# A change to a kernel

A Trainium2 kernel in raw Bass. Each change is traced through the code before it is run; then its result is given, and at the end why.

## The inputs

From the reference program:

~~~python
kernel_name = 'mk_conv_preact_d2_conv_nhwc768_r4_aff2fd'
~~~

The reference program's inputs, by name, type and shape:

~~~text
x: float32 [1, 16, 16, 192]
L0_conv_wq: float32 [192, 192]
L0_conv_bq: float32 [192]
L0_conv_wk: float32 [192, 192]
L0_conv_bk: float32 [192]
L0_conv_wv: float32 [192, 192]
L0_conv_bv: float32 [192]
L0_conv_wo: float32 [192, 192]
L0_conv_bo: float32 [192]
L0_conv_rel_pos_h: float32 [31, 16]
L0_conv_rel_pos_w: float32 [31, 16]
L1_conv_W_qkv: float32 [576, 192]
L1_conv_b_qkv: float32 [576]
L1_conv_A_q: float32 [4, 192]
L1_conv_B_q: float32 [192, 4]
L1_conv_A_v: float32 [4, 192]
L1_conv_B_v: float32 [192, 4]
L1_conv_rel_h: float32 [31, 16]
L1_conv_rel_w: float32 [31, 16]
L1_conv_W_proj: float32 [192, 192]
L1_conv_b_proj: float32 [192]
~~~

## The kernel

This version passes the check below.

~~~python
from contextlib import ExitStack
import concourse.bass as bass
from concourse import mybir
F32 = mybir.dt.float32
F32R = mybir.dt.float32r
ALU = mybir.AluOpType
ACT = mybir.ActivationFunctionType
AX = mybir.AxisListType
LAYERS = 2
P = 128
HW = 16
T = HW * HW
TT = T // P
C = 192
CH = 96
NC = C // CH
NH = 12
D = C // NH
G4 = 4
NG = NH // G4
PAIRS = NH // 2
GROUP = C // 32
R = 2 * HW - 1
RANK = 4
EPS = 1e-5
SCALE = [float(D) ** 0.5, float(D) ** -0.5]
LORA_SCALE = 1.0 / RANK
VW = 32
def attention_layers(nc, x, w_in0, w_out0, w_in1, w_out1, lora, rel, out):
    ctx = ExitStack()
    with ctx:
        def sb(name, shape, dt=F32):
            return ctx.enter_context(nc.sbuf_tensor(name, shape, dt))
        def sem(name):
            return ctx.enter_context(nc.semaphore(name))
        ident = sb("ident", [P, P])
        ident_r = sb("ident_r", [P, P], F32R)
        busy = sb("busy", [P, P], mybir.dt.bfloat16)
        group = sb("group", [CH, CH])
        member = sb("member", [CH, GROUP])
        warm = sb("warm", [1, 1])
        pow_exp = sb("pow_exp", [CH, NC])
        onehot = sb("onehot", [P, HW, HW])
        head_mask = sb("head_mask", [P, G4])
        pick_q = sb("pick_q", [P, G4, 64], F32R)
        pick_k = sb("pick_k", [P, G4, 64], F32R)
        pick_rh = sb("pick_rh", [P, G4, 64], F32R)
        pick_rl = sb("pick_rl", [P, G4, 64], F32R)
        win = [sb(f"win{l}", [CH + 1, NC, 3 * C]) for l in range(LAYERS)]
        wout = [sb(f"wout{l}", [P, 2, C]) for l in range(LAYERS)]
        lora_ab = sb("lora_ab", [RANK, 4, C])
        lora_rows = sb("lora_rows", [P, 4, C])
        rel_raw = sb("rel_raw", [P, LAYERS, 2 * R])
        rel_s = sb("rel_s", [P, LAYERS, 2, R])
        wide_hi = sb("wide_hi", [P, LAYERS, R], F32R)
        wide_lo = sb("wide_lo", [P, LAYERS, R], F32R)
        step = sb("step", [P, LAYERS, HW, HW])
        step_hi = sb("step_hi", [P, LAYERS, HW, HW], F32R)
        step_lo = sb("step_lo", [P, LAYERS, HW, HW], F32R)
        table_h = [sb(f"table_h{l}", [P, 2, HW, HW, G4], F32R) for l in range(LAYERS)]
        table_w = [sb(f"table_w{l}", [P, 2, R, G4], F32R) for l in range(LAYERS)]
        xt = [sb(f"xt{l}", [CH, NC, T]) for l in range(LAYERS)]
        stats = sb("stats", [CH, LAYERS, NC, 6])
        spread = sb("spread", [CH, NC, GROUP, 6])
        eps_records = sb("eps_records", [CH, NC, GROUP, 6])
        mv = sb("mv", [CH, LAYERS, NC, 2])
        rstd = sb("rstd", [CH, LAYERS, NC])
        xn = sb("xn", [CH + 1, NC, T])
        zq = sb("zq", [P, NG, T], F32R)
        zk = sb("zk", [P, NG, T], F32R)
        va = sb("va", [P, TT, NH, VW])
        rr_hi = sb("rr_hi", [P, NG, T], F32R)
        rr_lo = sb("rr_lo", [P, NG, T], F32R)
        qs = sb("qs", [P, NH, T], F32R)
        ks = sb("ks", [P, NH, T], F32R)
        nm = sb("nm", [P, PAIRS, 2, TT])
        nmhl = sb("nmhl", [P, PAIRS, 2, TT, 2], F32R)
        pt = sb("pt", [P, PAIRS, 2, TT, T])
        ot = sb("ot", [P, NG, T])
        rinv = sb("rinv", [P, NG, TT, G4])
        on = sb("on", [P, TT, C])
        ont = sb("ont", [P, 2, T])
        res = sb("res", [P, TT, C])
        ps = ctx.enter_context(nc.psum_tensor("ps", [P, 8, 512], F32))
        ld_x, ld_rel, ld_lora, stored = (sem(n) for n in ("ld_x", "ld_rel", "ld_lora", "stored"))
        ld_win = [sem(f"ld_win{l}") for l in range(LAYERS)]
        ld_wout = [sem(f"ld_wout{l}") for l in range(LAYERS)]
        zeroed, made_ident, made_group, made_ones, made_va, key_rows_sb = (sem(n) for n in (
            "zeroed", "made_ident", "made_group", "made_ones", "made_va", "key_rows_sb"))
        made_member, made_mask, made_pick = (sem(n) for n in ("made_member", "made_mask", "made_pick"))
        pick_zero, made_keys, made_ident_r, made_busy = (sem(n) for n in (
            "pick_zero", "made_keys", "made_ident_r", "made_busy"))
        (gn_ps, qk_ps, v_ps, rel_ps, k_ps, q_ps, r_ps, s_ps, st_ps, nmt_ps, o_ps, oq_ps, ont_ps,
         y_ps, lora_ps) = (sem(n) for n in (
            "gn_ps", "qk_ps", "v_ps", "rel_ps", "k_ps", "q_ps", "r_ps", "s_ps", "st_ps", "nmt_ps",
            "o_ps", "oq_ps", "ont_ps", "y_ps", "lora_ps"))
        (warmed, xt_sb, rels_sb, z_hi, rr_hi_sb, moved_act, nmt_sb, p_sb, ont_sb,
         ot_act, res_act) = (sem(n) for n in (
            "warmed", "xt_sb", "rels_sb", "z_hi", "rr_hi_sb", "moved_act", "nmt_sb", "p_sb",
            "ont_sb", "ot_act", "res_act"))
        (step_sb, parts_hi, parts_lo, wide_sb, pool_parts, tab_h, tab_w, bn, spread_sb, mv_sb, xn_sb, z_lo, v_sb, rr_lo_sb, moved_dve,
         max_sb, nm_hi, nm_lo, ot_sb, ri_sb, on_sb, wl_sb, res_dve) = (sem(n) for n in (
            "step_sb", "parts_hi", "parts_lo", "wide_sb", "pool_parts", "tab_h", "tab_w", "bn", "spread_sb", "mv_sb", "xn_sb", "z_lo", "v_sb",
            "rr_lo_sb", "moved_dve", "max_sb", "nm_hi", "nm_lo", "ot_sb", "ri_sb", "on_sb",
            "wl_sb", "res_dve"))
        rstd_sb = sem("rstd_sb")
        lora_zero, lora_sb = sem("lora_zero"), sem("lora_sb")
        X_BANK = [6, 7]
        GN_BANK = 4
        V_BANK = 3
        REL_BANK = 4
        K_BANK, Q_BANK, R_BANK = [1, 0, 0], [0, 1, 1], [2, 6, 2]
        S_BANK = [4, 5]
        ST_BANK = [6, 0]
        O_BANK, NM_BANK = [2, 2, 5], 3
        ONT_BANK = [3, 2]
        Y_BANK = 6
        LORA_BANK = [2, 3]
        ACT_MOVES = [("q", 0, 0), ("k", 0, 0), ("k", 1, 0), ("q", 1, 0), ("r", 0, 0), ("q", 1, 1),
                     ("r", 1, 0), ("r", 1, 1), ("k", 2, 0), ("k", 2, 1), ("q", 2, 0), ("r", 2, 0)]
        DVE_MOVES = [("q", 0, 1), ("k", 0, 1), ("k", 1, 1), ("r", 0, 1), ("q", 2, 1), ("r", 2, 1)]
        BUSY_AT_START = 33
        BUSY_BEFORE_RECORDS, BUSY_BEFORE_QK = [0, 8], [18, 2]
        ON_ROWS = [P, C - P]
        REL_ORDER = [(1, 0), (1, 1), (0, 0), (0, 1)]
        out_tokens = out.rearrange("b h w c -> (b h w) c").rearrange("(t p) c -> p t c", p=P)
        block = ctx.enter_context(nc.Block())
        @block.sync
        def _(sp):
            sp.dma_start(xt[0][:, :, :], x.rearrange("(k p) t -> p k t", p=CH)).then_inc(ld_x, 16)
            for l, (w_in, w_out) in enumerate(((w_in0, w_out0), (w_in1, w_out1))):
                for ic in range(NC):
                    sp.dma_start(win[l][0:CH, ic, :], w_in[ic * CH:(ic + 1) * CH, :]).then_inc(ld_win[l], 16)
                sp.dma_start(win[l][CH:CH + 1, 0, :], w_in[C:C + 1, :]).then_inc(ld_win[l], 16)
                if l == 0:
                    sp.dma_start(rel_raw[:, :, :], rel).then_inc(ld_rel, 16)
                    sp.dma_start(lora_ab[:, :, :], lora).then_inc(ld_lora, 16)
                sp.dma_start(wout[l][:, 0, :], w_out[0:P, :]).then_inc(ld_wout[l], 16)
                sp.dma_start(wout[l][0:C - P, 1, :], w_out[P:C, :]).then_inc(ld_wout[l], 16)
                sp.dma_start(wout[l][C - P:C - P + 1, 1, :], w_out[C:C + 1, :]).then_inc(ld_wout[l], 16)
            sp.wait_ge(res_act, 1)
            sp.wait_ge(res_dve, 1)
            sp.dma_start(out_tokens, res[:, :, :]).then_inc(stored, 16)
            sp.wait_ge(stored, 16)
        def by_heads(part, columns):
            return part.unsqueeze(2).to_broadcast([P, columns, G4])
        def head_columns(columns):
            return head_mask[:, :].unsqueeze(1).to_broadcast([P, columns, G4])
        def rel_src(which, half):
            v = ps[0:64, REL_BANK + 2 * which + half, 0:8 * NG * HW]
            if which == 0:
                return v.rearrange("p (h g w) -> p g h w", g=NG, w=HW)
            return v.rearrange("p (w g h) -> p g h w", g=NG, h=HW)
        def rel_dst(tile, which, half):
            v = tile[64 * which:64 * which + 64, :, :].rearrange("p g (h w) -> p g h w", w=HW)
            return v[:, :, 8 * half:8 * half + 8, :] if which == 0 else v[:, :, :, 8 * half:8 * half + 8]
        def chunk_rows(which, g):
            m = 64 * (g + NG * which)
            return ps[m % P:m % P + 64, m // P, 0:T]
        def move_args(l, move):
            kind, g, odd = move
            bank, tile, r, done = {"k": (K_BANK, ks, 0, k_ps), "q": (Q_BANK, qs, 0, q_ps),
                                   "r": (R_BANK, qs, 64, r_ps)}[kind]
            return (tile[r:r + 64, G4 * g + odd:G4 * g + odd + 3:2, :],
                    ps[64 * odd:64 * odd + 64, bank[g], :].rearrange("p (u t) -> p u t", t=T),
                    done, NG * l + g + 1)
        def key_onehots(n):
            return ks[64:P, 3 * n:3 * n + 3, :]
        onehots = onehot[64:P, :, :].rearrange("p a b -> p (a b)").unsqueeze(1).to_broadcast([64, 3, T])
        @block.gpsimd
        def _(pool):
            def inverse_deviation(l):
                pool.wait_ge(mv_sb, NC * l + NC)
                pool.tensor_tensor(rstd[:, l, :], mv[:, l, :, 1], pow_exp[:, :],
                                   ALU.pow).then_inc(rstd_sb, 1)
            pool.memset(ident[:, :], 0.0).then_inc(zeroed, 1)
            pool.wait_ge(zeroed, 1)
            pool.affine_select(out=ident[:, :], in_=ident[:, :], compare_op=ALU.not_equal, fill=1.0,
                               base=0, pattern=[[-1, P]], channel_multiplier=1).then_inc(made_ident, 1)
            pool.memset(group[:, :], 1.0).then_inc(zeroed, 1)
            pool.wait_ge(zeroed, 2)
            gv = group[:, :].rearrange("p (g k) -> p g k", k=GROUP)
            pool.affine_select(out=gv, in_=gv, compare_op=ALU.is_ge, fill=0.0, base=0,
                               pattern=[[-GROUP, CH // GROUP], [0, GROUP]],
                               channel_multiplier=1).then_inc(zeroed, 1)
            pool.wait_ge(zeroed, 3)
            pool.affine_select(out=gv, in_=gv, compare_op=ALU.is_ge, fill=0.0, base=GROUP - 1,
                               pattern=[[GROUP, CH // GROUP], [0, GROUP]],
                               channel_multiplier=-1).then_inc(made_group, 1)
            pool.memset(pow_exp[:, :], -0.5).then_inc(zeroed, 1)
            for n, (row, steps, first) in enumerate(((66, [-1, 0], 1), (81, [0, -1], 0),
                                                     (97, [-1, 0], 1), (112, [0, -1], 0))):
                pool.wait_ge(key_rows_sb, 2 + n)
                pool.affine_select(out=onehot[:, first:, :], in_=onehot[:, first:, :], compare_op=ALU.not_equal,
                                   fill=1.0, base=-row,
                                   pattern=[[steps[0], HW - first], [steps[1], HW]],
                                   channel_multiplier=1).then_inc(key_rows_sb, 1)
            inverse_deviation(0)
            pool.wait_ge(xn_sb, NC)
            def split_steps(l):
                pool.wait_ge(step_sb, 1)
                pool.tensor_copy(step_hi[:, l, :, :], step[:, l, :, :]).then_inc(pool_parts, 1)
                pool.tensor_copy(wide_hi[:, l, :], rel_s[:, l, 1, :]).then_inc(pool_parts, 1)
                pool.wait_ge(pool_parts, 2)
                pool.tensor_tensor(step_lo[:, l, :, :], step[:, l, :, :], step_hi[:, l, :, :].bitcast(F32),
                                   ALU.subtract).then_inc(pool_parts, 1)
                pool.tensor_tensor(wide_lo[:, l, :], rel_s[:, l, 1, :], wide_hi[:, l, :].bitcast(F32),
                                   ALU.subtract).then_inc(pool_parts, 1)
                pool.wait_ge(pool_parts, 4)
            def spread_steps(l, part):
                pool.tensor_tensor(table_h[l][:, part, :, :, :].rearrange("p i k j -> p (i k) j"),
                                   by_heads((step_hi, step_lo)[part][:, l, :, :].rearrange("p i k -> p (i k)").bitcast(F32),
                                            HW * HW),
                                   head_columns(HW * HW), ALU.mult).then_inc(tab_h, 1)
            def spread_wide(l, part):
                pool.tensor_tensor(table_w[l][:, part, :, :],
                                   by_heads((wide_hi, wide_lo)[part][:, l, :].bitcast(F32), R),
                                   head_columns(R), ALU.mult).then_inc(tab_w, 1)
            pool.wait_ge(made_mask, 1)
            pool.wait_ge(parts_hi, 1)
            spread_steps(0, 0)
            pool.wait_ge(parts_lo, 2)
            spread_steps(0, 1)
            pool.wait_ge(tab_h, 2)
            for n in range(2, 4):
                pool.tensor_copy(key_onehots(n), onehots).then_inc(made_keys, 1)
            pool.wait_ge(made_keys, 4)
            pool.memset(va[:, :, :, D:VW], 0.0).then_inc(zeroed, 1)
            pool.wait_ge(zeroed, 5)
            pool.memset(va[:, :, :, D:D + 1], 1.0).then_inc(made_va, 1)
            pool.wait_ge(made_va, 1)
            pool.memset(lora_rows[:, :, :], 0.0).then_inc(lora_zero, 1)
            pool.wait_ge(lora_zero, 1)
            pool.wait_ge(ld_lora, 16)
            pool.tensor_copy(lora_rows[0:RANK, :, :], lora_ab[:, :, :]).then_inc(lora_sb, 1)
            pool.wait_ge(lora_sb, 1)
            def split_maxima(l, p):
                pool.wait_ge(max_sb, NH * l + 2 * p + 2)
                pool.tensor_copy(nmhl[:, p, :, :, 0], nm[:, p, :, :]).then_inc(nm_hi, 1)
                pool.wait_ge(nm_hi, PAIRS * l + p + 1)
                pool.tensor_tensor(nmhl[:, p, :, :, 1], nm[:, p, :, :], nmhl[:, p, :, :, 0].bitcast(F32),
                                   ALU.subtract).then_inc(nm_lo, 1)
            for p in range(PAIRS):
                split_maxima(0, p)
            split_steps(1)
            for part in range(2):
                spread_wide(1, part)
                spread_steps(1, part)
            pool.wait_ge(tab_w, 4)
            pool.wait_ge(tab_h, 4)
            inverse_deviation(1)
            for p in range(PAIRS):
                split_maxima(1, p)
        @block.scalar
        def _(act):
            def copy(dst, src, scale=1.0):
                return act.activation(dst, src, ACT.Copy, scale=scale)
            def layer_input():
                for ic in range(NC):
                    act.wait_ge(bn, NC + ic + 1)
                    copy(xt[1][:, ic, :], ps[0:CH, X_BANK[ic], 0:T]).then_inc(xt_sb, 1)
            act.activation(warm[:, :], nc.const_aps.scalar_like(0.0, warm[:, :]), ACT.Exp).then_inc(warmed, 1)
            act.wait_ge(made_ident, 1)
            by_head = ident[:, :].rearrange("p (s j c) -> p j s c", s=2, j=G4)
            by_pos = ident[:, :].rearrange("p (k j) -> p j k", j=G4)
            copy(ident_r[:, :], ident[:, :]).then_inc(made_ident_r, 1)
            for n in range(2):
                copy(pick_k[:, :, :].rearrange("p j (s r c) -> p r j s c", s=2, r=2)[:, n],
                     by_head).then_inc(made_pick, 1)
            for n in range(2):
                copy(pick_q[:, :, :].rearrange("p j (r s c) -> p r j s c", s=2, r=2)[:, n],
                     by_head).then_inc(made_pick, 1)
            copy(pick_rh[:, :, 2:33], by_pos[:, :, 1:32]).then_inc(made_pick, 1)
            copy(pick_rl[:, :, 33:64], by_pos[:, :, 1:32]).then_inc(made_pick, 1)
            act.wait_ge(ld_rel, 16)
            for l in range(LAYERS):
                copy(rel_s[:, l, :, :].rearrange("p s r -> p (s r)"), rel_raw[:, l, :],
                     scale=1.0 / SCALE[l]).then_inc(rels_sb, 1)
            act.wait_ge(key_rows_sb, 6)
            copy(key_onehots(0), onehots).then_inc(made_keys, 1)
            act.wait_ge(step_sb, 1)
            copy(step_hi[:, 0, :, :], step[:, 0, :, :]).then_inc(parts_hi, 1)
            act.wait_ge(rels_sb, LAYERS)
            copy(wide_hi[:, 0, :], rel_s[:, 0, 1, :]).then_inc(parts_hi, 1)
            copy(key_onehots(1), onehots).then_inc(made_keys, 1)
            def move(l, n):
                dst, src, done, count = move_args(l, ACT_MOVES[n])
                act.wait_ge(done, count)
                copy(dst, src).then_inc(moved_act, 1)
            def max_rows(l, p):
                act.wait_ge(nmt_ps, PAIRS * l + p + 1)
                copy(qs[64:66, 2 * p:2 * p + 2, :], ps[0:2, NM_BANK, :].rearrange("p (a t) -> p a t", t=T)
                     ).then_inc(nmt_sb, 1)
            def probabilities(l, p):
                act.wait_ge(st_ps, PAIRS * l + p + 1)
                act.activation(pt[:, p, :, :, :].rearrange("p a k t -> p a (k t)"),
                               ps[:, ST_BANK[p % 2]:ST_BANK[p % 2] + 2, :], ACT.Exp,
                               scale=SCALE[l]).then_inc(p_sb, 1)
            for l in range(LAYERS):
                if l == 1:
                    layer_input()
                for which in range(2):
                    for g in range(NG):
                        act.wait_ge(qk_ps, 3 * l + (64 * (g + NG * which)) // P + 1)
                        copy((zq, zk)[which][0:64, g, :], chunk_rows(which, g)).then_inc(z_hi, 1)
                move(l, 0)
                for n, (which, half) in enumerate(REL_ORDER):
                    act.wait_ge(rel_ps, 4 * l + n + 1)
                    copy(rel_dst(rr_hi, which, half), rel_src(which, half)).then_inc(rr_hi_sb, 1)
                    if n == 0:
                        move(l, 1)
                for n in range(2, 10):
                    move(l, n)
                max_rows(l, 0)
                move(l, 10)
                max_rows(l, 1)
                probabilities(l, 0)
                move(l, 11)
                for p in range(1, PAIRS):
                    if p + 1 < PAIRS:
                        max_rows(l, p + 1)
                    probabilities(l, p)
                act.wait_ge(o_ps, NG * l + 3)
                copy(ot[:, 2, :], ps[:, O_BANK[2], 0:T]).then_inc(ot_act, 1)
                for kc in range(2):
                    act.wait_ge(ont_ps, 2 * l + kc + 1)
                    copy(ont[0:ON_ROWS[kc], kc, :],
                         ps[0:ON_ROWS[kc], ONT_BANK[kc], 0:T]).then_inc(ont_sb, 1)
            act.wait_ge(y_ps, NC + 1)
            copy(res[:, 0, :], ps[:, Y_BANK, 0:C]).then_inc(res_act, 1)
        @block.vector
        def _(dve):
            dve.memset(busy[:, :], 0.0).then_inc(made_busy, 1)
            dve.memset(xn[CH:CH + 1, 0, :], 1.0).then_inc(made_ones, 1)
            dve.memset(ont[C - P:C - P + 1, 1, :], 1.0).then_inc(made_ones, 1)
            dve.memset(onehot[:, :, :], 0.0).then_inc(key_rows_sb, 1)
            dve.memset(pick_rh[:, :, 0:2].bitcast(F32), 0.0).then_inc(pick_zero, 1)
            dve.memset(pick_rh[:, :, 33:64].bitcast(F32), 0.0).then_inc(pick_zero, 1)
            dve.memset(pick_rl[:, :, 0:33].bitcast(F32), 0.0).then_inc(pick_zero, 1)
            dve.wait_ge(key_rows_sb, 1)
            dve.memset(onehot[64:66, :, :], 1.0).then_inc(key_rows_sb, 1)
            dve.wait_ge(made_ident, 1)
            dve.tensor_reduce(head_mask[:, :], ident[:, :].rearrange("p (s j c) -> p j s c", s=2, j=G4),
                              AX.XY, ALU.add).then_inc(made_mask, 1)
            dve.tensor_reduce(member[:, :], ident[0:CH, 0:CH].rearrange("p (g k) -> p k g", k=GROUP),
                              AX.X, ALU.add).then_inc(made_member, 1)
            dve.memset(eps_records[:, :, :, :], 0.0).then_inc(made_member, 1)
            dve.wait_ge(made_member, 2)
            dve.tensor_scalar(eps_records[:, :, :, 2:6:3],
                              member[:, :].unsqueeze(1).unsqueeze(3).to_broadcast([CH, NC, GROUP, 2]),
                              EPS * T / 2, None, ALU.mult).then_inc(made_member, 1)
            def move(l, n):
                dst, src, done, count = move_args(l, DVE_MOVES[n])
                dve.wait_ge(done, count)
                dve.tensor_copy(dst, src).then_inc(moved_dve, 1)
            def normalise(l, g):
                dve.wait_ge(oq_ps, NG * l + g + 1)
                q = ps[:, O_BANK[g], T:2 * T].rearrange("p (t j d) -> p t j d", t=TT, j=G4)
                dve.reciprocal(rinv[:, g, :, :], q[:, :, :, D]).then_inc(ri_sb, 1)
                dve.wait_ge(ri_sb, NG * l + g + 1)
                dve.tensor_tensor(
                    on[:, :, 64 * g:64 * g + 64].rearrange("p t (j d) -> p t j d", d=D), q[:, :, :, 0:D],
                    rinv[:, g, :, :].unsqueeze(3).to_broadcast([P, TT, G4, D]), ALU.mult).then_inc(on_sb, 1)
            def maxima(l, p):
                for a in range(2):
                    dve.wait_ge(s_ps, NH * l + 2 * p + a + 1)
                    dve.tensor_reduce(nm[:, p, a, :], ps[:, S_BANK[a], :].rearrange("p (t k) -> p t k", k=T),
                                      AX.X, ALU.max, negate=True).then_inc(max_sb, 1)
            def out_columns(l, g):
                dve.wait_ge(o_ps, NG * l + g + 1)
                dve.tensor_copy(ot[:, g, :], ps[:, O_BANK[g], 0:T]).then_inc(ot_sb, 1)
            def values(l):
                dve.wait_ge(v_ps, l + 1)
                dve.tensor_copy(va[:, :, :, 0:D], ps[:, V_BANK, 0:TT * C].rearrange("p (t h d) -> p t h d", t=TT, d=D)
                                ).then_inc(v_sb, 1)
            def lora(s):
                dve.wait_ge(ld_win[1], 48)
                dve.wait_ge(lora_ps, s + 1)
                cols = win[1][0:CH, :, 2 * s * C:(2 * s + 1) * C]
                dve.scalar_tensor_tensor(
                    out=cols, in0=ps[0:CH, LORA_BANK[s], 0:2 * C].rearrange("p (k n) -> p k n", k=NC),
                    scalar=LORA_SCALE, in1=cols, op0=ALU.mult, op1=ALU.add).then_inc(wl_sb, 1)
            for l in range(LAYERS):
                for ic in range(NC):
                    if l == 0:
                        dve.wait_ge(ld_x, 16)
                        source = xt[0][:, ic, :]
                    else:
                        dve.wait_ge(y_ps, ic + 1)
                        source = ps[0:CH, X_BANK[ic], 0:T]
                    dve.bn_stats(stats[:, l, ic, :], source).then_inc(bn, 1)
                dve.wait_ge(bn, NC * l + NC)
                dve.tensor_tensor(spread[:, :, :, :],
                                  stats[:, l, :, :].unsqueeze(2).to_broadcast([CH, NC, GROUP, 6]),
                                  member[:, :].unsqueeze(1).unsqueeze(3).to_broadcast([CH, NC, GROUP, 6]),
                                  ALU.mult).then_inc(spread_sb, 1)
                dve.wait_ge(gn_ps, l + 1)
                for ic in range(NC):
                    dve.bn_aggr(mv[:, l, ic, :], ps[0:CH, GN_BANK, 6 * GROUP * ic:6 * GROUP * (ic + 1)]
                                ).then_inc(mv_sb, 1)
                if l == 0:
                    dve.wait_ge(rels_sb, LAYERS)
                    heights = rel_s[:, :, 0, :]
                    ahead = bass.AP(heights.tensor, heights.offset, [*heights.ap[0:2], [1, HW], [1, HW]])
                    dve.tensor_tensor(step[:, :, :, :], ahead,
                                      rel_s[:, :, 0, 0:HW].unsqueeze(3).to_broadcast([P, LAYERS, HW, HW]),
                                      ALU.subtract).then_inc(step_sb, 1)
                dve.wait_ge(mv_sb, NC * l + NC)
                if l == 1:
                    lora(0)
                    dve.wait_ge(xt_sb, NC)
                dve.wait_ge(rstd_sb, l + 1)
                for ic in range(NC):
                    dve.tensor_scalar(xn[0:CH, ic, :], xt[l][:, ic, :], mv[:, l, ic, 0:1],
                                      rstd[:, l, ic:ic + 1], ALU.subtract, ALU.mult).then_inc(xn_sb, 1)
                if l == 1:
                    lora(1)
                if l == 0:
                    dve.wait_ge(parts_hi, 2)
                    dve.tensor_tensor(wide_lo[:, 0, :], rel_s[:, 0, 1, :], wide_hi[:, 0, :].bitcast(F32),
                                      ALU.subtract).then_inc(parts_lo, 1)
                    dve.wait_ge(step_sb, 1)
                    dve.tensor_tensor(step_lo[:, 0, :, :], step[:, 0, :, :], step_hi[:, 0, :, :].bitcast(F32),
                                      ALU.subtract).then_inc(parts_lo, 1)
                    dve.wait_ge(made_mask, 1)
                    dve.wait_ge(parts_lo, 1)
                    for part, half in enumerate((wide_hi, wide_lo)):
                        dve.tensor_tensor(table_w[0][:, part, :, :], by_heads(half[:, 0, :].bitcast(F32), R),
                                          head_columns(R), ALU.mult).then_inc(tab_w, 1)
                for which in range(2):
                    for g in range(NG):
                        z = (zq, zk)[which]
                        dve.wait_ge(z_hi, 6 * l + NG * which + g + 1)
                        dve.tensor_tensor(z[64:P, g, :], chunk_rows(which, g), z[0:64, g, :].bitcast(F32),
                                          ALU.subtract).then_inc(z_lo, 1)
                move(l, 0)
                for n, (which, half) in enumerate(REL_ORDER):
                    dve.wait_ge(rr_hi_sb, 4 * l + n + 1)
                    dve.tensor_tensor(rel_dst(rr_lo, which, half), rel_src(which, half),
                                      rel_dst(rr_hi, which, half).bitcast(F32),
                                      ALU.subtract).then_inc(rr_lo_sb, 1)
                    if n == 0:
                        move(l, 1)
                move(l, 2)
                move(l, 3)
                values(l)
                maxima(l, 0)
                maxima(l, 1)
                move(l, 4)
                maxima(l, 2)
                maxima(l, 3)
                move(l, 5)
                for p in range(4, PAIRS):
                    maxima(l, p)
                out_columns(l, 0)
                normalise(l, 0)
                out_columns(l, 1)
                normalise(l, 1)
                normalise(l, 2)
            dve.wait_ge(y_ps, NC + 2)
            dve.tensor_copy(res[:, 1, :], ps[:, Y_BANK + 1, 0:C]).then_inc(res_dve, 1)
        @block.tensor
        def _(pe):
            mm = pe.matmul
            def keep_busy(n, bank=5):
                for _ in range(n):
                    mm(ps[:, bank, 0:P], busy[:, :], busy[:, :], start=True, stop=True)
            pe.wait_ge(made_busy, 1)
            keep_busy(BUSY_AT_START)
            def group_records(l):
                records = ps[0:CH, GN_BANK, 0:NC * GROUP * 6]
                pe.wait_ge(made_group, 1)
                pe.wait_ge(made_member, 3)
                mm(records, group[:, :], eps_records[:, :, :, :].rearrange("p i k s -> p (i k s)"),
                   start=True, stop=False)
                pe.wait_ge(spread_sb, l + 1)
                mm(records, group[:, :], spread[:, :, :, :].rearrange("p i k s -> p (i k s)"),
                   start=False, stop=True).then_inc(gn_ps, 1)
            def moved(l, *moves):
                for engine_moves, signal in ((ACT_MOVES, moved_act), (DVE_MOVES, moved_dve)):
                    last = max((engine_moves.index(m) + 1 for m in moves if m in engine_moves), default=0)
                    if last:
                        pe.wait_ge(signal, len(engine_moves) * l + last)
            def both(kind, g):
                return (kind, g, 0), (kind, g, 1)
            def key_rows(l, g):
                if g == 0:
                    pe.wait_ge(made_pick, 2)
                    pe.wait_ge(z_lo, 6 * l + NG + 1)
                elif g == 1:
                    pe.wait_ge(z_lo, 6 * l + NG + 2)
                    moved(l, *both("q", 0))
                else:
                    pe.wait_ge(z_lo, 6 * l + NG + 3)
                    moved(l, *both("k", 1))
                for u in range(2):
                    last = mm(ps[:, K_BANK[g], u * T:(u + 1) * T],
                              pick_k[:, 2 * u:2 * u + 2, :].rearrange("p j n -> p (j n)"), zk[:, g, :],
                              start=True, stop=True)
                last.then_inc(k_ps, 1)
            def query_rows(l, g):
                if g == 0:
                    pe.wait_ge(made_pick, 6)
                    pe.wait_ge(z_lo, 6 * l + 2)
                elif g == 1:
                    moved(l, *both("k", 0))
                else:
                    moved(l, *both("q", 1))
                for u in range(2):
                    last = mm(ps[:, Q_BANK[g], u * T:(u + 1) * T],
                              pick_q[:, 2 * u:2 * u + 2, :].rearrange("p j n -> p (j n)"), zq[:, g, :],
                              start=True, stop=True)
                last.then_inc(q_ps, 1)
            def relative_rows(l, g):
                if g == 0:
                    pe.wait_ge(pick_zero, 3)
                    pe.wait_ge(z_lo, 6 * l + 6)
                elif g == 1:
                    pe.wait_ge(rr_lo_sb, 4 * l + 2)
                else:
                    moved(l, *both("r", 0))
                for part, (pick, rr, split) in enumerate(((pick_rh, rr_hi, rr_hi_sb), (pick_rl, rr_lo, rr_lo_sb))):
                    pe.wait_ge(split, 4 * l + 4)
                    for u in range(2):
                        last = mm(ps[:, R_BANK[g], u * T:(u + 1) * T],
                                  pick[:, 2 * u:2 * u + 2, :].rearrange("p j n -> p (j n)"), rr[:, g, :],
                                  start=(part == 0 and u == 0), stop=(part == 1), skip_group_check=True)
                last.then_inc(r_ps, 1)
            def scores(l, p, heads=(0, 1)):
                if p == 0:
                    pe.wait_ge(made_keys, 4)
                    pe.wait_ge(rr_lo_sb, 4 * l + 4)
                moved(l, *both("k", p // 2), *both("q", p // 2), *both("r", p // 2))
                for a in heads:
                    if p >= 1:
                        pe.wait_ge(max_sb, NH * l + 2 * p + a - 1)
                    for t in range(TT):
                        last = mm(ps[:, S_BANK[a], t * T:(t + 1) * T],
                                  qs[:, 2 * p + a, t * P:(t + 1) * P], ks[:, 2 * p + a, :],
                                  start=True, stop=True)
                    last.then_inc(s_ps, 1)
            def turn_max(l, p):
                if p == 0:
                    pe.wait_ge(made_ident_r, 1)
                    pe.wait_ge(v_sb, l + 1)
                else:
                    pe.wait_ge(nmt_sb, PAIRS * l + p)
                pe.wait_ge(nm_lo, PAIRS * l + p + 1)
                for a in range(2):
                    for t in range(TT):
                        last = mm(ps[0:2, NM_BANK, a * T + t * P:a * T + (t + 1) * P], nmhl[:, p, a, t, :],
                                  ident_r[:, :], start=True, stop=True)
                last.then_inc(nmt_ps, 1)
            def scores_t(l, p):
                if p == 0:
                    moved(l, *both("r", 1))
                elif p == 1:
                    moved(l, *both("k", 2), *both("q", 2))
                else:
                    pe.wait_ge(p_sb, PAIRS * l + p - 1)
                pe.wait_ge(nmt_sb, PAIRS * l + p + 1)
                for a in range(2):
                    for t in range(TT):
                        last = mm(ps[:, ST_BANK[p % 2] + a, t * T:(t + 1) * T],
                                  ks[:, 2 * p + a, t * P:(t + 1) * P], qs[:, 2 * p + a, :],
                                  start=True, stop=True)
                last.then_inc(st_ps, 1)
            def probs_v(l, g):
                if g == 0:
                    moved(l, *both("r", 2))
                    pe.wait_ge(v_sb, l + 1)
                    pe.wait_ge(made_va, 1)
                elif g == 1:
                    pe.wait_ge(on_sb, NG * l + 1)
                else:
                    pe.wait_ge(max_sb, NH * l + NH)
                pe.wait_ge(p_sb, PAIRS * l + 2 * g + 2)
                for t in range(TT):
                    for j in range(G4):
                        last = mm(ps[32 * j:32 * j + 32, O_BANK[g], 0:T], va[:, t, G4 * g + j, :],
                                  pt[:, 2 * g + j // 2, j % 2, t, :], start=(t == 0), stop=(t == TT - 1))
                last.then_inc(o_ps, 1)
            def turn_out(l, g):
                if g < 2:
                    pe.wait_ge(ot_sb, 2 * l + g + 1)
                else:
                    pe.wait_ge(ot_act, l + 1)
                for t in range(TT):
                    last = pe.transpose(ps[:, O_BANK[g], T + t * P:T + (t + 1) * P],
                                        ot[:, g, t * P:(t + 1) * P], ident[:, :])
                last.then_inc(oq_ps, 1)
            def turn_on(l, kc):
                pe.wait_ge(on_sb, NG * l + 2 + kc)
                for t in range(TT):
                    last = pe.transpose(ps[0:ON_ROWS[kc], ONT_BANK[kc], t * P:(t + 1) * P],
                                        on[:, t, kc * P:kc * P + ON_ROWS[kc]], ident[:, :])
                last.then_inc(ont_ps, 1)
            def residual(l, m):
                pe.wait_ge(p_sb, PAIRS * l + PAIRS - 1)
                if l == 0:
                    mm(ps[0:CH, Y_BANK + m, 0:T], ident[0:CH, 0:CH], xt[0][:, m, :], start=True,
                       stop=False, skip_group_check=True)
                else:
                    pe.wait_ge(xt_sb, NC)
                    for ic in range(NC):
                        mm(ps[:, Y_BANK + m, ic * CH:(ic + 1) * CH], xt[1][:, ic, m * P:(m + 1) * P],
                           ident[0:CH, 0:CH], start=(ic == 0), stop=False, is_transpose=True,
                           skip_group_check=True)
            def output_product(l, kc, m):
                k = ON_ROWS[kc] + kc
                if l == 0:
                    return mm(ps[0:CH, Y_BANK + m, 0:T], wout[0][0:k, kc, m * CH:(m + 1) * CH],
                              ont[0:k, kc, :], start=False, stop=(kc == 1), skip_group_check=True)
                return mm(ps[:, Y_BANK + m, 0:C], ont[0:k, kc, m * P:(m + 1) * P],
                          wout[1][0:k, kc, :], start=False, stop=(kc == 1), skip_group_check=True)
            def lora_columns(s):
                pe.wait_ge(lora_sb, 1)
                for ic in range(NC):
                    last = mm(ps[0:CH, LORA_BANK[s], ic * C:(ic + 1) * C],
                              lora_rows[:, s, ic * CH:(ic + 1) * CH], lora_rows[:, 2 + s, :],
                              start=True, stop=True)
                last.then_inc(lora_ps, 1)
            def values(l, t):
                for ic in range(NC):
                    rows = CH + 1 - ic
                    last = mm(ps[:, V_BANK, t * C:(t + 1) * C], xn[0:rows, ic, t * P:(t + 1) * P],
                              win[l][0:rows, ic, 2 * C:3 * C], start=(ic == 0 and t == 0), stop=(ic == 1), skip_group_check=True)
                if t == 1:
                    last.then_inc(v_ps, 1)
            for l in range(LAYERS):
                keep_busy(BUSY_BEFORE_RECORDS[l])
                group_records(l)
                if l == 1:
                    lora_columns(0)
                    lora_columns(1)
                keep_busy(BUSY_BEFORE_QK[l])
                pe.wait_ge(xn_sb, 2 * l + 1)
                pe.wait_ge(made_ones, 2)
                pe.wait_ge(ld_win[l], 48)
                if l == 1:
                    pe.wait_ge(wl_sb, 1)
                for ic, m in ((0, 0), (1, 0), (0, 1), (1, 1), (0, 2), (1, 2)):
                    if (ic, m) == (1, 0):
                        pe.wait_ge(xn_sb, 2 * l + 2)
                    rows = CH + 1 - ic
                    last = mm(ps[:, m, 0:T], win[l][0:rows, ic, m * P:(m + 1) * P], xn[0:rows, ic, :],
                              start=(ic == 0), stop=(ic == 1))
                    if ic == 1:
                        last.then_inc(qk_ps, 1)
                if l == 1:
                    pe.wait_ge(wl_sb, 2)
                values(l, 0)
                query_rows(l, 0)
                pe.wait_ge(z_lo, 6 * l + NG)
                pe.wait_ge(tab_w, 2 * l + 2)
                for which, half in REL_ORDER:
                    if (which, half) == (0, 0):
                        pe.wait_ge(tab_h, 2 * l + 2)
                    for i in range(8 * half, 8 * half + 8):
                        if which == 0:
                            moving = zq[:, :, i * HW:(i + 1) * HW]
                        else:
                            moving = zq[:, :, :].rearrange("p g (h w) -> p g h w", w=HW)[:, :, :, i]
                        b, c = REL_BANK + 2 * which + half, (i % 8) * NG * HW
                        for part in range(2):
                            if which == 0:
                                rows = table_h[l][:, part, HW - 1 - i, :, :]
                            else:
                                rows = table_w[l][:, part, HW - 1 - i:2 * HW - 1 - i, :]
                            last = mm(ps[0:64, b, c:c + NG * HW], rows.rearrange("p r j -> p (r j)"), moving,
                                      start=(part == 0), stop=(part == 1))
                    last.then_inc(rel_ps, 1)
                    if (which, half) == (1, 0):
                        key_rows(l, 0)
                key_rows(l, 1)
                query_rows(l, 1)
                values(l, 1)
                relative_rows(l, 0)
                relative_rows(l, 1)
                scores(l, 0)
                key_rows(l, 2)
                relative_rows(l, 2)
                scores(l, 1)
                query_rows(l, 2)
                turn_max(l, 0)
                scores(l, 2)
                scores_t(l, 0)
                turn_max(l, 1)
                scores_t(l, 1)
                scores(l, 3)
                turn_max(l, 2)
                scores_t(l, 2)
                turn_max(l, 3)
                scores(l, 4)
                scores_t(l, 3)
                probs_v(l, 0)
                scores(l, 5)
                turn_max(l, 4)
                scores_t(l, 4)
                turn_out(l, 0)
                turn_max(l, 5)
                scores_t(l, 5)
                probs_v(l, 1)
                turn_out(l, 1)
                probs_v(l, 2)
                residual(l, 0)
                turn_out(l, 2)
                turn_on(l, 0)
                residual(l, 1)
                turn_on(l, 1)
                pe.wait_ge(ld_wout[l], 48)
                pe.wait_ge(ont_sb, 2 * l + 1)
                for m in range(2):
                    output_product(l, 0, m)
                pe.wait_ge(ont_sb, 2 * l + 2)
                for m in range(2):
                    output_product(l, 1, m).then_inc(y_ps, 1)
def kernel(**inputs):
    import numpy as _np
    import concourse.bacc as _bacc
    from concourse import mybir as _mybir
    from concourse.bass_utils import run_bass_kernel_spmd as _run
    nc = _bacc.Bacc("TRN2", target_bir_lowering=False, num_devices=1)
    w = {name: _np.asarray(a) for name, a in inputs.items()}
    def with_bias(row, weights, bias):
        return _np.insert(weights, row, bias, axis=0)
    def columns(rel):
        return _np.tile(rel[::-1].T, (P // D, 1))
    packed = {
        "x": w["x"].reshape(T, C).T,
        "w_in0": with_bias(C, _np.concatenate([w[f"L0_conv_w{n}"] for n in "qkv"], axis=1),
                           _np.concatenate([w[f"L0_conv_b{n}"] for n in "qkv"])),
        "w_out0": with_bias(C, w["L0_conv_wo"], w["L0_conv_bo"]),
        "w_in1": with_bias(C, w["L1_conv_W_qkv"].T, w["L1_conv_b_qkv"]),
        "w_out1": with_bias(C, w["L1_conv_W_proj"].T, w["L1_conv_b_proj"]),
        "lora": _np.stack([w["L1_conv_A_q"], w["L1_conv_A_v"], w["L1_conv_B_q"].T, w["L1_conv_B_v"].T], axis=1),
        "rel": _np.concatenate([columns(w[n]) for n in ("L0_conv_rel_pos_h", "L0_conv_rel_pos_w",
                                                        "L1_conv_rel_h", "L1_conv_rel_w")], axis=1)
        .reshape(P, LAYERS, 2 * R),
    }
    arrays, args = {}, []
    for name, a in packed.items():
        a = _np.ascontiguousarray(a)
        arrays[f"in_{name}_dram"] = a
        args.append(nc.dram_tensor(f"in_{name}_dram", a.shape, _mybir.dt.from_np(a.dtype), kind="ExternalInput").ap())
    args.append(nc.dram_tensor("out_0_dram", (1, HW, HW, C), F32, kind="ExternalOutput").ap())
    attention_layers(nc, *args)
    r = _run(nc, [arrays], core_ids=[0])
    return r.results[0]["out_0_dram"]
~~~

## The check

Each version is built for the chip and then run in the instruction-level simulator with its race detector on. The run must end, and the outputs must be finite and agree with the reference within bounds. A version can fail by a data race, a semaphore race, a deadlock, NaN or inf, wrong values, a read of memory that it has not written, or a refusal by the build. The simulator fills memory that was never written with NaN and refuses most reads of bytes that still belong to an earlier tile.

## Change 1, to the kernel above

~~~diff
--- before.py
+++ after.py
@@ -82,7 +82,8 @@
         ont = sb("ont", [P, 2, T])
         res = sb("res", [P, TT, C])
         ps = ctx.enter_context(nc.psum_tensor("ps", [P, 8, 512], F32))
-        ld_x, ld_rel, ld_lora, stored = (sem(n) for n in ("ld_x", "ld_rel", "ld_lora", "stored"))
+        ld_rel, ld_lora, stored = (sem(n) for n in ("ld_rel", "ld_lora", "stored"))
+        ld_x = [sem(f"ld_x{ic}") for ic in range(NC)]
         ld_win = [sem(f"ld_win{l}") for l in range(LAYERS)]
         ld_wout = [sem(f"ld_wout{l}") for l in range(LAYERS)]
         zeroed, made_ident, made_group, made_ones, made_va, key_rows_sb = (sem(n) for n in (
@@ -106,7 +107,7 @@
         rstd_sb = sem("rstd_sb")
         lora_zero, lora_sb = sem("lora_zero"), sem("lora_sb")
         X_BANK = [6, 7]
-        GN_BANK = 4
+        GN_BANK = [4, 0]
         V_BANK = 3
         REL_BANK = 4
         K_BANK, Q_BANK, R_BANK = [1, 0, 0], [0, 1, 1], [2, 6, 2]
@@ -120,14 +121,15 @@
                      ("r", 1, 0), ("r", 1, 1), ("k", 2, 0), ("k", 2, 1), ("q", 2, 0), ("r", 2, 0)]
         DVE_MOVES = [("q", 0, 1), ("k", 0, 1), ("k", 1, 1), ("r", 0, 1), ("q", 2, 1), ("r", 2, 1)]
         BUSY_AT_START = 33
-        BUSY_BEFORE_RECORDS, BUSY_BEFORE_QK = [0, 8], [18, 2]
+        BUSY_BEFORE_RECORDS, BUSY_BEFORE_QK = [0, 0], [14, 2]
         ON_ROWS = [P, C - P]
         REL_ORDER = [(1, 0), (1, 1), (0, 0), (0, 1)]
         out_tokens = out.rearrange("b h w c -> (b h w) c").rearrange("(t p) c -> p t c", p=P)
         block = ctx.enter_context(nc.Block())
         @block.sync
         def _(sp):
-            sp.dma_start(xt[0][:, :, :], x.rearrange("(k p) t -> p k t", p=CH)).then_inc(ld_x, 16)
+            for ic in range(NC):
+                sp.dma_start(xt[0][:, ic, :], x[ic * CH:(ic + 1) * CH, :]).then_inc(ld_x[ic], 16)
             for l, (w_in, w_out) in enumerate(((w_in0, w_out0), (w_in1, w_out1))):
                 for ic in range(NC):
                     sp.dma_start(win[l][0:CH, ic, :], w_in[ic * CH:(ic + 1) * CH, :]).then_inc(ld_win[l], 16)
@@ -170,9 +172,10 @@
         @block.gpsimd
         def _(pool):
             def inverse_deviation(l):
-                pool.wait_ge(mv_sb, NC * l + NC)
-                pool.tensor_tensor(rstd[:, l, :], mv[:, l, :, 1], pow_exp[:, :],
-                                   ALU.pow).then_inc(rstd_sb, 1)
+                for ic in range(NC):
+                    pool.wait_ge(mv_sb, NC * l + ic + 1)
+                    pool.tensor_tensor(rstd[:, l, ic:ic + 1], mv[:, l, ic, 1:2], pow_exp[:, ic:ic + 1],
+                                       ALU.pow).then_inc(rstd_sb, 1)
             pool.memset(ident[:, :], 0.0).then_inc(zeroed, 1)
             pool.wait_ge(zeroed, 1)
             pool.affine_select(out=ident[:, :], in_=ident[:, :], compare_op=ALU.not_equal, fill=1.0,
@@ -383,21 +386,22 @@
             for l in range(LAYERS):
                 for ic in range(NC):
                     if l == 0:
-                        dve.wait_ge(ld_x, 16)
+                        dve.wait_ge(ld_x[ic], 16)
                         source = xt[0][:, ic, :]
                     else:
                         dve.wait_ge(y_ps, ic + 1)
                         source = ps[0:CH, X_BANK[ic], 0:T]
                     dve.bn_stats(stats[:, l, ic, :], source).then_inc(bn, 1)
-                dve.wait_ge(bn, NC * l + NC)
-                dve.tensor_tensor(spread[:, :, :, :],
-                                  stats[:, l, :, :].unsqueeze(2).to_broadcast([CH, NC, GROUP, 6]),
-                                  member[:, :].unsqueeze(1).unsqueeze(3).to_broadcast([CH, NC, GROUP, 6]),
-                                  ALU.mult).then_inc(spread_sb, 1)
-                dve.wait_ge(gn_ps, l + 1)
-                for ic in range(NC):
-                    dve.bn_aggr(mv[:, l, ic, :], ps[0:CH, GN_BANK, 6 * GROUP * ic:6 * GROUP * (ic + 1)]
-                                ).then_inc(mv_sb, 1)
+                    if l == 0 and ic == 0:
+                        dve.wait_ge(made_member, 1)
+                    dve.wait_ge(bn, NC * l + ic + 1)
+                    dve.tensor_tensor(spread[:, ic, :, :],
+                                      stats[:, l, ic, :].unsqueeze(1).to_broadcast([CH, GROUP, 6]),
+                                      member[:, :].unsqueeze(2).to_broadcast([CH, GROUP, 6]),
+                                      ALU.mult).then_inc(spread_sb, 1)
+                for ic in range(NC):
+                    dve.wait_ge(gn_ps, NC * l + ic + 1)
+                    dve.bn_aggr(mv[:, l, ic, :], ps[0:CH, GN_BANK[ic], 0:6 * GROUP]).then_inc(mv_sb, 1)
                 if l == 0:
                     dve.wait_ge(rels_sb, LAYERS)
                     heights = rel_s[:, :, 0, :]
@@ -409,8 +413,8 @@
                 if l == 1:
                     lora(0)
                     dve.wait_ge(xt_sb, NC)
-                dve.wait_ge(rstd_sb, l + 1)
-                for ic in range(NC):
+                for ic in range(NC):
+                    dve.wait_ge(rstd_sb, NC * l + ic + 1)
                     dve.tensor_scalar(xn[0:CH, ic, :], xt[l][:, ic, :], mv[:, l, ic, 0:1],
                                       rstd[:, l, ic:ic + 1], ALU.subtract, ALU.mult).then_inc(xn_sb, 1)
                 if l == 1:
@@ -468,14 +472,15 @@
             pe.wait_ge(made_busy, 1)
             keep_busy(BUSY_AT_START)
             def group_records(l):
-                records = ps[0:CH, GN_BANK, 0:NC * GROUP * 6]
                 pe.wait_ge(made_group, 1)
                 pe.wait_ge(made_member, 3)
-                mm(records, group[:, :], eps_records[:, :, :, :].rearrange("p i k s -> p (i k s)"),
-                   start=True, stop=False)
-                pe.wait_ge(spread_sb, l + 1)
-                mm(records, group[:, :], spread[:, :, :, :].rearrange("p i k s -> p (i k s)"),
-                   start=False, stop=True).then_inc(gn_ps, 1)
+                for ic in range(NC):
+                    records = ps[0:CH, GN_BANK[ic], 0:GROUP * 6]
+                    mm(records, group[:, :], eps_records[:, ic, :, :].rearrange("p k s -> p (k s)"),
+                       start=True, stop=False)
+                    pe.wait_ge(spread_sb, NC * l + ic + 1)
+                    mm(records, group[:, :], spread[:, ic, :, :].rearrange("p k s -> p (k s)"),
+                       start=False, stop=True).then_inc(gn_ps, 1)
             def moved(l, *moves):
                 for engine_moves, signal in ((ACT_MOVES, moved_act), (DVE_MOVES, moved_dve)):
                     last = max((engine_moves.index(m) + 1 for m in moves if m in engine_moves), default=0)
@@ -629,9 +634,10 @@
                     last.then_inc(v_ps, 1)
             for l in range(LAYERS):
                 keep_busy(BUSY_BEFORE_RECORDS[l])
+                if l == 1:
+                    lora_columns(0)
                 group_records(l)
                 if l == 1:
-                    lora_columns(0)
                     lora_columns(1)
                 keep_busy(BUSY_BEFORE_QK[l])
                 pe.wait_ge(xn_sb, 2 * l + 1)
@@ -639,7 +645,7 @@
                 pe.wait_ge(ld_win[l], 48)
                 if l == 1:
                     pe.wait_ge(wl_sb, 1)
-                for ic, m in ((0, 0), (1, 0), (0, 1), (1, 1), (0, 2), (1, 2)):
+                for ic, m in ((0, 0), (0, 1), (1, 0), (1, 1), (0, 2), (1, 2)):
                     if (ic, m) == (1, 0):
                         pe.wait_ge(xn_sb, 2 * l + 2)
                     rows = CH + 1 - ic
~~~

### Trace

1. Hunks in order.
- `ld_x` becomes two semaphores.
- `GN_BANK` becomes `[4, 0]`.
- Busy counts fall to `[0, 0], [14, 2]`.
- The x load becomes two DMAs of 96 rows into `xt[0][:, ic, :]`.
- Pool's `inverse_deviation` becomes two [96,1] powers with two `rstd_sb` increments.
- The DVE statistics loop writes `spread[:, ic]` per chunk, with `spread_sb` twice per layer. `bn_aggr` reads `GN_BANK[ic]` columns 0:36 and waits on `gn_ps` per chunk.
- The normalisation waits `rstd_sb` per chunk.
- PE `group_records` runs two accumulation pairs.
- `lora_columns(0)` moves ahead of `group_records(1)`.
- The q/k product order becomes (0,0),(0,1),(1,0),(1,1),(0,2),(1,2).

2. Input load. `packed["x"]` has shape (192,256), so `x[ic * CH:(ic + 1) * CH, :]` gives rows 0:96 and 96:192, each [96,256], matching `xt[0][:, ic, :]`. This is the same mapping as `(k p) t -> p k t`. Does any reader still use the old `ld_x`? Only DVE did, and it now has `dve.wait_ge(ld_x[ic], 16)`. Each semaphore has one DMA, and the Trainium skill (DMA: Bandwidth & Descriptors) says the full 16 means all data landed. The later readers of `xt[0]` are DVE's `tensor_scalar` (after both waits) and PE's `residual` (long after `spread_sb` 2). The generator unpacks three names from three strings.

3. DVE statistics, l=0. For ic=0: wait `ld_x[0]`, `bn_stats` makes bn=1, wait made_member 1, wait bn 1, then the product makes spread_sb=1. For ic=1: bn=2, spread_sb=2. For l=1: bn 3, spread_sb 3, bn 4, spread_sb 4.
Is `member` complete at the product? DVE has already passed `dve.wait_ge(made_member, 2)` in its prologue, and `member` carries the first increment, so the new wait is redundant but satisfiable.
Shapes: `stats[:, l, ic, :]` is [96,6], unsqueezed to [96,1,6] and broadcast to [96,6,6]. `member` is [96,6], unsqueezed to [96,6,1] and broadcast likewise. The output `spread[:, ic, :, :]` is [96,6,6]. All are fp32 in SBUF from partition 0.
ACT's `act.wait_ge(bn, NC + ic + 1)` sees the same bn numbering as before.

4. Could the l=1 `spread` write overtake PE's l=0 read? DVE passed gn_ps 2 in layer 0, and that increment sits on the matmul that read `spread[:, 1]`; PE matmuls finish in order. Covered.

5. `group_records`. Each chunk: eps matmul with start=True over [96,36], wait `spread_sb` `NC * l + ic + 1`, second matmul start=False, gn_ps +1. Values are 1,2 for l=0 and 3,4 for l=1, matching `dve.wait_ge(gn_ps, NC * l + ic + 1)`.
The skill (PSUM) says `first_mm` clears the whole bank's bits on the quadrants written; chunk 0 uses bank 4 and chunk 1 bank 0, so neither clears the other. That separation also keeps DVE's `bn_aggr` on bank 4 away from PE's writes to bank 0.
`eps_records` is finished by `made_member` 3. The slice of 36 columns equals the width that `bn_aggr` took before, and each chunk's records start at column 0 of its own bank on both sides.

6. Bank 0 is the new tenant; who used it before and after? For l=0 nothing touches it earlier, since `keep_busy` uses bank 5.
For l=1 the last layer-0 users are ST tiles with p odd (`ST_BANK[1]` = 0, banks 0 and 1), read by ACT `probabilities`. `probs_v(0, 2)` executed `pe.wait_ge(p_sb, PAIRS * l + 2 * g + 2)`, that is 6, so all six exponentials are finished before PE reaches layer 1. The earlier K and Q moves out of bank 0 were waited on before ST used it.
Next user: the q/k product m=0 writes bank 0 with start=True. Does it wait for `bn_aggr` of chunk 1? PE waits `xn_sb` 2l+1, and DVE issues that `tensor_scalar` only after `dve.wait_ge(mv_sb, NC * l + NC)`, which is kept. For l=0 that is mv_sb 2, for l=1 it is 4. So the read of bank 0 is complete. As for that wait, the context line shows it remains.

7. Pool powers. mv_sb waits 1 and 2, then 3 and 4; DVE increments mv_sb in order. Operands `rstd[:, l, ic:ic + 1]`, `mv[:, l, ic, 1:2]`, `pow_exp[:, ic:ic + 1]` are all [96,1] in SBUF, legal for GpSimd. Chunk 0's read and DVE's simultaneous write of `mv[:, l, 1]` are disjoint bytes.
`pow_exp` was set by a Pool memset with no direct wait; but Pool later waits `key_rows_sb` 5, whose last increments come from its own subsequent `affine_select` instructions. Each Q7 core serves its own 16 partitions, and the power reads the very partitions that core wrote, so no cross-core read arises.
DVE waits `rstd_sb` 1,2 then 3,4; it is the only waiter, and Pool the only producer.

8. Normalisation and the new product order. xn_sb counts 1,2,3,4 are unchanged. PE waits 2l+1, then runs (0,0) into bank 0 and (0,1) into bank 1, both reading only `xn[0:97, 0, :]`, whose row 96 is covered by `made_ones` 2. At (1,0) it waits 2l+2 before reading chunk 1, and the remaining products follow that.
Groups open together in banks 0 and 1 are in separate zero regions. `qk_ps` increments fall at (1,0), (1,1), (1,2), still m=0,1,2, so ACT's count `3 * l + m + 1` picks the right bank. Bank 1 is written earlier than before: its previous layer-0 reader is again `probabilities`, covered by p_sb 6.
ACT reading bank 0 at the first qk_ps meets PE in bank 1 or 2 only.

9. `lora_columns(0)` moved. It writes bank 2. The last layer-0 readers of bank 2 are ACT's copy of `ONT_BANK[1]`, finished by PE's `pe.wait_ge(ont_sb, 2 * l + 2)`, and DVE's `normalise`, finished by `on_sb` 3 in `turn_on(1)`. Bank 3 for `lora_columns(1)` was freed by ont_sb 1. `lora_ps` order is still 0 then 1. DVE's `lora(0)` reads bank 2 before q/k m=2 overwrites it, by `pe.wait_ge(wl_sb, 1)`; bank 3 by wl_sb 2 before `values`.
`lora(0)` edits columns 0:192 of `win[1]`, read only after that same wait.

10. Deadlock scan at l=1. PE needs lora_sb (Pool, layer 0), then spread_sb 3 and 4, which need y_ps 1 and 2, already issued by PE. DVE then needs gn_ps 3 and 4, mv_sb, lora_ps 1 (already issued), xt_sb (needs bn only), rstd_sb (Pool after its layer-0 work). No cycle. The removed busy matmuls carried no semaphore; bank 5's remaining busy writes come after `on_sb` 3.

11. Weighing: no fault was met. The riskiest access is the record matmul and `bn_aggr` in bank 0, closed before by p_sb 6 and after by PE's wait on `xn_sb`. The arithmetic is the same as before, split by chunk. The forecast is a pass.

Verdict before the run: it passes the check (chance of passing: 93 in 100).

### Result

The version passed the check.

## Why change 1 passed

A near version failed with a semaphore race:

~~~text
SemaphoreRace: DVE (I-382) waits for semaphore $100 ld_x >= 16, which can be met by SP (I-52) (incremented it to 16) and also by SP (I-53) (incremented it to 32): on hardware the wait may pass after either.
~~~

From that version to this one:

~~~diff
--- before.py
+++ after.py
@@ -83,5 +83,6 @@
         res = sb("res", [P, TT, C])
         ps = ctx.enter_context(nc.psum_tensor("ps", [P, 8, 512], F32))
-        ld_x, ld_rel, ld_lora, stored = (sem(n) for n in ("ld_x", "ld_rel", "ld_lora", "stored"))
+        ld_rel, ld_lora, stored = (sem(n) for n in ("ld_rel", "ld_lora", "stored"))
+        ld_x = [sem(f"ld_x{ic}") for ic in range(NC)]
         ld_win = [sem(f"ld_win{l}") for l in range(LAYERS)]
         ld_wout = [sem(f"ld_wout{l}") for l in range(LAYERS)]
@@ -129,5 +130,5 @@
         def _(sp):
             for ic in range(NC):
-                sp.dma_start(xt[0][:, ic, :], x[ic * CH:(ic + 1) * CH, :]).then_inc(ld_x, 16)
+                sp.dma_start(xt[0][:, ic, :], x[ic * CH:(ic + 1) * CH, :]).then_inc(ld_x[ic], 16)
             for l, (w_in, w_out) in enumerate(((w_in0, w_out0), (w_in1, w_out1))):
                 for ic in range(NC):
@@ -386,5 +387,5 @@
                 for ic in range(NC):
                     if l == 0:
-                        dve.wait_ge(ld_x, 16 * (ic + 1))
+                        dve.wait_ge(ld_x[ic], 16)
                         source = xt[0][:, ic, :]
                     else:
@@ -645,5 +646,5 @@
                 if l == 1:
                     pe.wait_ge(wl_sb, 1)
-                for ic, m in ((0, 0), (1, 0), (0, 1), (1, 1), (0, 2), (1, 2)):
+                for ic, m in ((0, 0), (0, 1), (1, 0), (1, 1), (0, 2), (1, 2)):
                     if (ic, m) == (1, 0):
                         pe.wait_ge(xn_sb, 2 * l + 2)
~~~

The place most easily broken is the split load of x. Two SP DMAs now fill `xt[0][:, 0, :]` and `xt[0][:, 1, :]`, and DVE starts `bn_stats` on the first half while the second may still be in flight.

The near version gave both DMAs one semaphore and had DVE `wait_ge(ld_x, 16 * (ic + 1))`. The message says the wait for 16 can be met by I-52 or by I-53: either DMA may finish first, so 16 does not name the first half. The rule is in the message; the Trainium skill's page on DMA gives the mechanism. A DMA's 16 is the sum of separate engine completions, and two DMAs in flight on one semaphore can fill the count together before the first has fully landed. Issue order on SP does not help.

Here `ld_x = [sem(f"ld_x{ic}") for ic in range(NC)]`, `.then_inc(ld_x[ic], 16)` and `dve.wait_ge(ld_x[ic], 16)` give each half its own count, so 16 can come from one DMA only. The kernel before the change had one DMA on `ld_x`, so the same wait was sound there.

The borrowed bank 0 is kept safe by `pe.wait_ge(p_sb, PAIRS * l + 2 * g + 2)` before and `pe.wait_ge(xn_sb, 2 * l + 1)` after. Behaviour on a chip was not run.

The trace in hindsight. The forecast was right. Step 2 decided it: it tied each semaphore to one DMA and its full 16, exactly what the near version lacked. It did not spell out what a shared semaphore would have allowed.

Step 8 has a false clause: ACT reading bank 0 "meets PE in bank 1 or 2 only". After the q/k products PE also runs `values(l, 0)` in bank 3. It returns to bank 0 only in `query_rows(l, 0)`, after `z_lo` reaches 6l + 2, so no conflict follows.

Step 6 also has a false clause: "the context line shows it remains". No hunk prints `dve.wait_ge(mv_sb, NC * l + NC)`. It stands in the printed kernel between two hunks, which is why it is unchanged; the conclusion holds.

The result settles, for the simulator, the doubts on bank 0, the moved `lora_columns(0)` and the reordered products. No step rested on a line that the printed kernel and diff both leave out.

To carry over. When one DMA load is split so that a consumer can start on the first part, check that each part has its own semaphore, or that the later part's increment is ordered after the first part's or after the wait; a threshold of 16 on a semaphore that two in-flight DMAs increment does not say which part has landed.
